# Final chunk of the attention: softmax denominators summed and spread by TensorE instead of a DRAM round trip, with a new tail for normalising, projecting and adding the residual

A Trainium2 kernel in raw Bass, reviewed for correctness before it was run.

## The reference

~~~python
import numpy as np
import jax
import jax.numpy as jnp
def _softmax(x, axis=-1):
    return jax.nn.softmax(x, axis=axis)
def _gelu(x):
    return jax.nn.gelu(x, approximate=True)
def _silu(x):
    return jax.nn.silu(x)
def _sigmoid(x):
    return jax.nn.sigmoid(x)
def _layernorm(x, axis=-1, eps=1e-05):
    m = jnp.mean(x, axis=axis, keepdims=True)
    v = jnp.var(x, axis=axis, keepdims=True)
    return (x - m) / jnp.sqrt(v + eps)
def _scatter_add(tgt, idx, src, axis=0):
    return tgt.at[idx].add(src)
def _segment_sum(src, seg, n):
    return jax.ops.segment_sum(src, seg, n)
kernel_name = 'mk_conv_preact_d2_conv_nhwc512_r4_dd1042'
def setup_inputs(seed: int=0):
    np.random.seed(seed)
    _w = jnp.asarray
    def _rec_inputs():
        import jax
        import jax.numpy as jnp
        _gk = jax.random.key(seed)
        x = -0.0002091 + 1 * jax.random.normal(jax.random.fold_in(_gk, 1), (16, 28, 28, 128), jnp.float32)
        return x
    x = _rec_inputs()
    def _L0_conv_setup():
        import jax, jax.numpy as jnp
        import numpy as np
        from jax import lax
        NUM_GROUPS = 32
        key = jax.random.key(seed)
        kx, kw = jax.random.split(key)
        B, H, Wd, Cin = (16, 28, 28, 128)
        filters = 128
        x = jax.random.normal(kx, (B, H, Wd, Cin), dtype=jnp.float32)
        W = jax.random.normal(kw, (3, 3, Cin // NUM_GROUPS, filters), dtype=jnp.float32) * 0.05
        return {'x': x, 'W': W}
    _L0_conv_all = _L0_conv_setup()
    _L0_conv_in = {k: v for k, v in _L0_conv_all.items() if k in ('W',)}
    del _L0_conv_all
    def _L1_conv_setup():
        import jax, jax.numpy as jnp
        import numpy as np
        DIM = 128
        HEADS = 16
        HEAD_DIM = DIM // HEADS
        K = 7
        R = (K - 1) // 2
        SCALE = HEAD_DIM ** (-0.5)
        key = jax.random.key(seed)
        k0, k1, k2, k3 = jax.random.split(key, 4)
        x = jax.random.normal(k0, (8, 56, 56, DIM), jnp.float32)
        w_qkv = jax.random.normal(k1, (DIM, 3 * DIM), jnp.float32) * 0.02
        b_qkv = jnp.zeros((3 * DIM,), jnp.float32)
        rpb = jax.random.normal(k2, (HEADS, 2 * K - 1, 2 * K - 1), jnp.float32) * 0.02
        w_proj = jax.random.normal(k3, (DIM, DIM), jnp.float32) * 0.02
        b_proj = jnp.zeros((DIM,), jnp.float32)
        return {'x': x, 'w_qkv': w_qkv, 'b_qkv': b_qkv, 'rpb': rpb, 'w_proj': w_proj, 'b_proj': b_proj}
    _L1_conv_all = _L1_conv_setup()
    _L1_conv_in = {k: v for k, v in _L1_conv_all.items() if k in ('w_qkv', 'b_qkv', 'rpb', 'w_proj', 'b_proj')}
    del _L1_conv_all
    return {'x': x, 'L0_conv_W': _L0_conv_in['W'], 'L1_conv_w_qkv': _L1_conv_in['w_qkv'], 'L1_conv_b_qkv': _L1_conv_in['b_qkv'], 'L1_conv_rpb': _L1_conv_in['rpb'], 'L1_conv_w_proj': _L1_conv_in['w_proj'], 'L1_conv_b_proj': _L1_conv_in['b_proj']}
def reference(x, L0_conv_W, L1_conv_w_qkv, L1_conv_b_qkv, L1_conv_rpb, L1_conv_w_proj, L1_conv_b_proj):
    import jax
    import jax.numpy as jnp
    def _L0_conv_ref(x, W):
        import jax, jax.numpy as jnp
        import numpy as np
        from jax import lax
        NUM_GROUPS = 32
        return lax.conv_general_dilated(x, W, window_strides=(1, 1), padding='SAME', dimension_numbers=('NHWC', 'HWIO', 'NHWC'), feature_group_count=NUM_GROUPS)
    def _L1_conv_ref(x, w_qkv, b_qkv, rpb, w_proj, b_proj):
        import jax, jax.numpy as jnp
        import numpy as np
        DIM = 128
        HEADS = 16
        HEAD_DIM = DIM // HEADS
        K = 7
        R = (K - 1) // 2
        SCALE = HEAD_DIM ** (-0.5)
        B, H, W, C = x.shape
        qkv = (x @ w_qkv + b_qkv).reshape(B, H, W, 3, HEADS, HEAD_DIM)
        qkv = jnp.transpose(qkv, (3, 0, 4, 1, 2, 5))
        q, k, v = (qkv[0] * SCALE, qkv[1], qkv[2])
        start_h = jnp.clip(jnp.arange(H) - R, 0, H - K)
        start_w = jnp.clip(jnp.arange(W) - R, 0, W - K)
        qi_h = jnp.arange(H)
        qi_w = jnp.arange(W)
        logits = []
        for a in range(K):
            ih = start_h + a
            bh = ih + (K - 1) - qi_h
            for b in range(K):
                iw = start_w + b
                bw = iw + (K - 1) - qi_w
                ks = k[:, :, ih][:, :, :, iw]
                bias = rpb[:, bh][:, :, bw]
                logits.append(jnp.einsum('bnhwd,bnhwd->bnhw', q, ks) + bias[None])
        logits = jnp.stack(logits, axis=-1)
        attn = jax.nn.softmax(logits, axis=-1)
        out = jnp.zeros_like(q)
        i = 0
        for a in range(K):
            ih = start_h + a
            for b in range(K):
                iw = start_w + b
                vs = v[:, :, ih][:, :, :, iw]
                out = out + attn[..., i, None] * vs
                i += 1
        out = jnp.transpose(out, (0, 2, 3, 1, 4)).reshape(B, H, W, C)
        return out @ w_proj + b_proj
    def _gn(v, G=32, eps=1e-05):
        B_, H_, W_, C_ = v.shape
        g = v.reshape(B_, H_, W_, G, C_ // G)
        m = jnp.mean(g, axis=(1, 2, 4), keepdims=True)
        s = jnp.var(g, axis=(1, 2, 4), keepdims=True)
        return ((g - m) / jnp.sqrt(s + eps)).reshape(v.shape)
    def _ln_c(v, eps=1e-06):
        m = jnp.mean(v, axis=-1, keepdims=True)
        s = jnp.var(v, axis=-1, keepdims=True)
        return (v - m) / jnp.sqrt(s + eps)
    def _ln_t(v, eps=1e-05):
        m = jnp.mean(v, axis=-1, keepdims=True)
        s = jnp.var(v, axis=-1, keepdims=True)
        return (v - m) / jnp.sqrt(s + eps)
    def _to_tokens(v):
        B_, H_, W_, C_ = v.shape
        return v.reshape(B_, H_ * W_, C_)
    def _from_tokens(t, like):
        return t.reshape(like.shape)
    x = x + _L0_conv_ref(_gn(x), L0_conv_W)
    x = x + _L1_conv_ref(_gn(x), L1_conv_w_qkv, L1_conv_b_qkv, L1_conv_rpb, L1_conv_w_proj, L1_conv_b_proj)
    return x
_drawn_inputs = setup_inputs
def setup_inputs(seed=0):
    import zlib
    import numpy as np
    out = dict(_drawn_inputs(seed))
    spreads = {'L1_conv_b_qkv': (0.0, 0.416), 'L1_conv_b_proj': (0.0, 0.1)}
    factors = {'L1_conv_w_qkv': 8.0, 'L1_conv_rpb': 8.0, 'L1_conv_w_proj': 2.697}
    for name, (base, spread) in spreads.items():
        noise = np.random.default_rng([zlib.crc32(name.encode()), seed]).standard_normal(out[name].shape)
        drawn = base * np.exp(spread * noise) if base else spread * noise
        out[name] = jnp.asarray(drawn.astype(out[name].dtype))
    for name, factor in factors.items():
        out[name] = (out[name] * factor).astype(out[name].dtype)
    return out
~~~

## The kernel before

This version passed the check below.

Parts that the change does not touch are left out, as marked.

~~~python
from contextlib import ExitStack
import concourse.bass as bass
from concourse import mybir
IMAGES, SIDE, CH = 16, 28, 128
POS = SIDE * SIDE
HEADS, HEAD_DIM = 16, 8
WIN, REACH = 7, 3
TABLE = 2 * WIN - 1
HALF = POS // 2
HALF_ROWS = SIDE // 2
NORM_GROUP = 4
PAD = SIDE + 2
PIECES, PIECE = 7, POS // 7
PATCH = 8
ROWS_OF_PATCHES = SIDE // 2
OUTER_PATCHES = 3 * ROWS_OF_PATCHES
MIDDLE_PATCHES = ROWS_OF_PATCHES // 2
PATCHES = OUTER_PATCHES + MIDDLE_PATCHES
CHUNK_Q = PATCH * PATCHES
TILES = 16
OUTER_W, MIDDLE_W, MIDDLE_COL = 16, 10, 9
OUTER_COL = (0, SIDE - OUTER_W)
STRIP = PAD * OUTER_W
MIDDLE_AT = 2 * STRIP
VALUES = MIDDLE_AT + 320
MIDDLE_FIRST, MIDDLE_ROWS = (0, 12), 19
CHUNK_KEYS = STRIP + 192
PAIRS = ((0, 1), (0, 0), (0, 2), (2, 0), (1, 1), (1, 0))
KEY_SLOTS = (slice(0, 3), slice(4, 6), slice(3, 4))
QUERY_SLOTS = (slice(1, 6, 2), slice(0, 5, 4), slice(2, 3))
HEAD_ROWS = len(PAIRS) * HEAD_DIM
PEAK_ROW = 2 * HEAD_ROWS
HEAD_PAIRS = HEADS // 2
WINDOWS = 14
GROUPS, GROUP_HEADS = 8, 2
GROUP_DIMS = GROUP_HEADS * HEAD_DIM
VALUE_COLS = GROUP_DIMS + GROUP_HEADS
X_RING = 4
OUTER_KINDS = (0, 1, 2, 12, 13)
NEG = -1.0e30
CHUNK_BANKS = 9
PATCH_KEYS = 80
BIAS_PATCHES = 25
# ... lines 44 to 60 left out
BIAS_COLS = 2 * HEADS * PATCH * (3 * len(OUTER_KINDS) + MIDDLE_PATCHES)
# ... lines 62 to 78 left out
PATCH_COL = ((0, 1, 5), (1, 5, 6))
LEFT, WHOLE, RIGHT = (0, 0, 0), (0, 1, 1), (1, 2, 6)
PATCH_SOURCES = [(r, source) for r in range(len(OUTER_KINDS)) for source in (LEFT, WHOLE, RIGHT)]
# ... lines 82 to 86 left out
SEL_OUTER = TABLE * OUTER_W
SEL_MIDDLE_FIRST = -4
SEL_MIDDLE = 24 * MIDDLE_W
SEL_COLS = 24 * SEL_OUTER + 4 * SEL_MIDDLE
TABLE_SPLIT = 7
TABLE_PARTS = (TABLE_SPLIT * TABLE, (TABLE - TABLE_SPLIT) * TABLE)
def query_of(a, n, q, j):
    r, c = divmod(q, 4)
    if n < ROWS_OF_PATCHES:
        return 2 * n + r, 16 * a + 4 * j + c
    first = middle_tile(a, n)[0] - OUTER_PATCHES
    return 2 * (MIDDLE_PATCHES * a + first + j) + r, 12 + c
def selection_at(a, n, q, j):
    row, col = query_of(a, n, q, j)
    if n < ROWS_OF_PATCHES:
        first = 2 * outer_window(n) - 1
        return (12 * a + col - 16 * a) * SEL_OUTER + (first - row + WIN - 1) * OUTER_W
    first = middle_tile(a, n)[2]
    return 24 * SEL_OUTER + (col - 12) * SEL_MIDDLE + (first - row + WIN - 1 - SEL_MIDDLE_FIRST) * MIDDLE_W
C_ID, C_GROUP, C_HEAD, C_OUT, CONSTS = 0, 128, 256, 272, 274
BF16_ONE = 0x3F80
def constants():
    import numpy as np
    c = np.zeros((128, CONSTS), np.float32)
    window = np.zeros((128, BIAS_COLS // HEADS), np.float32)
    p = np.arange(128)
    c[:, C_ID:C_ID + 128] = np.eye(128)
    c[:, C_GROUP:C_GROUP + 128] = p[:, None] // NORM_GROUP == p[None] // NORM_GROUP
    c[:, C_HEAD:C_HEAD + HEADS] = (p % HEADS)[:, None] == np.arange(HEADS)[None]
    own = np.where(p % 32 < GROUP_DIMS, p % 32 // HEAD_DIM, p % 32 - GROUP_DIMS)
    c[:, C_OUT:C_OUT + GROUP_HEADS] = own[:, None] == np.arange(GROUP_HEADS)[None]
    for a in range(2):
        for n, at, count in bias_kinds(a):
            if n < ROWS_OF_PATCHES:
                krow, kcol = 2 * outer_window(n) - 1 + p // OUTER_W, OUTER_COL[a] + p % OUTER_W
            else:
                krow, kcol = middle_tile(a, n)[2] + p // MIDDLE_W, MIDDLE_COL + p % MIDDLE_W
            for q in range(PATCH):
                for j in range(count):
                    row, col = query_of(a, n, q, j)
                    r0, c0 = (min(max(z - REACH, 0), SIDE - WIN) for z in (row, col))
                    seen = (krow >= r0) & (krow < r0 + WIN) & (kcol >= c0) & (kcol < c0 + WIN)
# ... lines 129 to 143 left out
def build(nc, x, conv_w, w_qkv, b_qkv, rpb, w_proj, b_proj, const, window, select, out):
    F32, BF16 = mybir.dt.float32, mybir.dt.bfloat16
    ALU, ACT, AX = mybir.AluOpType, mybir.ActivationFunctionType, mybir.AxisListType
    SCALE = float(HEAD_DIM) ** -0.5
    x_mid = nc.dram_tensor("x_mid", (IMAGES, CH, POS), F32, kind="Internal").ap()
    q_parts = nc.dram_tensor("q_parts", (2, 2, len(PAIRS), HEAD_DIM, 2, HEAD_PAIRS, CHUNK_Q), BF16, kind="Internal").ap()
    k_parts = nc.dram_tensor("k_parts", (2, 2, len(PAIRS), HEAD_DIM, 2, HEAD_PAIRS, CHUNK_KEYS), BF16, kind="Internal").ap()
    sums = nc.dram_tensor("sums", (2, 8, 2 * CHUNK_Q), F32, kind="Internal").ap()
    ctx = ExitStack()
    with ctx:
        CREDIT = {"weighted": 4, "scores": 1, "selected": 2,
                  "value_out": 1, "summed": 1, "normed": 1, "out_done": 1}
        def sb(name, shape, dt=F32):
            return ctx.enter_context(nc.sbuf_tensor(name, shape, dt))
        cst = sb("cst", [128, CONSTS])
        identb = sb("identb", [128, 128], BF16)
        wqkv = sb("wqkv", [128, 3 * CH])
        wqk = sb("wqk", [128, 2, CH])
        bqkv = sb("bqkv", [128, 3])
        wproj = sb("wproj", [128, 2, CH])
        bproj = sb("bproj", [128, 1])
        scratch = sb("scratch", [128, 1])
        mvs = [sb(f"mv{i}", [128, IMAGES, 2]) for i in range(2)]
        smalls = [sb(f"small{i}", [128, 7, IMAGES]) for i in range(2)]
        credits = sb("credits", [128, len(CREDIT)])
        stats = sb("stats", [128, IMAGES, 12])
        wconv = sb("wconv", [128, 9, CH])
# ... lines 171 to 173 left out
        S = sb("S", [128, 4, 512])
        VT = sb("VT", [128, 4, GROUPS, VALUE_COLS])
# ... lines 176 to 184 left out
        SEL_RING = 3
# ... lines 186 to 192 left out
        X = area[0][:, :].rearrange("p (i n) -> p i n", n=POS)
# ... lines 194 to 200 left out
        KP, QP = HEAD_PAIRS * CHUNK_KEYS // 2, HEAD_PAIRS * CHUNK_Q
# ... lines 202 to 210 left out
        V = [part(1, 8512 + i * VALUES, VALUES) for i in range(2)]
        qf = part(1, 11072, POS)
        qparts = [part(1, 11856 + i * CHUNK_Q, CHUNK_Q, BF16) for i in range(3)]
        KINDS = [(a, n, at, count) for a in range(2) for n, at, count in bias_kinds(a)]
        def turned_bias(k):
            return PS[:, VALUE + k % 2, 0:64].bitcast(BF16)
        PS = ctx.enter_context(nc.psum_tensor("PS", [128, 8, 512], F32))
        SCORE, SUM, VALUE, PEAK, MISC = 0, 2, 4, 5, 6
        ROWS_IN = 16 * 3
        s = {name: ctx.enter_context(nc.semaphore("s_" + name)) for name in (
            "misc_in", "misc_out", "rows_in0", "rows_in1", "first_in", "outer_in", "middle_in", "scores", "biased", "probs",
            "weighted", "selected", "summed", "qbd", "qbd_too", "peak_in", "peak_out", "value_in", "value_out", "lead", "rest",
            "second", "third", "k_stored", "q_stored", "sums_out", "packed_in", "recip", "recip_out", "den_in", "normed",
            "xa_in", "xr_in", "residual", "out_done", "xn_ready",
            "init", "spaces", "weights", "scratch", "warm", "cleared", "x_mid_out", "pool_loaded", "const_in", "loaded",
            "xin_in0", "xin_in1", "xin_in2", "xin_in3", "xin_turned", "xin_kept", "table_in", "table_split",
            "table_picked", "table_kept", "rounded", "turned", "placed", "dve_chain", "mean_in", "mean_sum", "var_in",
            "var_sum", "sqrt_in", "sqrt_out", "padded_ready", "conv", "conv_added", "stats_in", "stats_out", "wconv_in")}
        def wait(eng, name, k):
            k += CREDIT.get(name, 0)
            assert k >= 0, (name, k)
            eng.wait_ge(s[name], k)
        ident, group = cst[:, C_ID:C_ID + 128], cst[:, C_GROUP:C_GROUP + 128]
        MEAN, RSTD = 0, 1
        INITS, SPACES, WEIGHTS = 10, 5, 3
        SMALL_LOADS, POOL_LOADS = 16 * (3 + 2 * HEAD_DIM), 16 * (GROUPS + 2 + 1)
        MISC_FIRST, CHUNKS = 8, 2 * IMAGES
        block = ctx.enter_context(nc.Block())
        Q, KEY, VAL = range(3)
        PROJECTED = {1: (Q, 0), 3: (Q, 1), 5: (VAL, 0), 7: (VAL, 1), 26: (KEY, 0), 28: (KEY, 1)}
        MISC_PROJECT, MISC_TURN = 13, 8
        SPREAD_FROM = 10
        SPREAD = ({10: (0, 1), 11: (2,), 12: (3,), 13: (4,), 14: (8, 9, 10), 15: (11, 12, 13), 0: (14, 15)},
                  {10: (0,), 11: (1,), 12: (2,), 13: (3,), 14: (9, 10), 15: (12, 13), 0: (14, 15)})
        SPREAD_TOO = ({10: (5,), 11: (6, 7)}, {10: (4,), 11: (5,), 12: (6, 7), 14: (8,), 15: (11,)})
        SLOTS = 2 * IMAGES
        TURN_FROM = X_RING
        UNITS = 2 * len(KINDS)
        TABLE_SLOT, PATCH_SLOT = 3, 17
        FIRST_QKV = {18: (KEY, 0), 18.5: (KEY, 1), 19: (Q, 0), 19.5: (Q, 1), 20: (VAL, 0), 20.5: (VAL, 1)}
        NEXT_KEYS = {24: (KEY, 0), 24.5: (KEY, 1)}
        CHAINS = ((0, 0, None), (0, 1, 4), (0, 2, 8), (0, 3, 12), (1, 0, 15), (1, 1, 19), (1, 2, 26), (1, 3, None))
        STATS_BANK, TURN_BANK, LAST_STATS_BANK = SUM, SUM + 1, MISC + 1
        FIRST_PEAKS = {26: (0, 1, 2), 27: (3, 4, 5), 28: (6, 7, 8)}
        FIRST_SPREAD = {21: 3, 22: 3, 23: 3, 24: 4}
# ... lines 256 to 258 left out
            return TURN_BANK, TURN_BANK
        def units_at(h):
            return [u for u in range(2 * (h - TABLE_SLOT), 2 * (h - TABLE_SLOT) + 2) if 0 <= u < UNITS]
        def patches_at(h):
            return [k for k in range(2 * (h - PATCH_SLOT), 2 * (h - PATCH_SLOT) + 2) if 0 <= k < len(PATCH_SOURCES)]
        def chain_at(h, step):
            return [k for k, (_, _, at) in enumerate(CHAINS) if at is not None and at + step == h]
        def unit_bank(u):
            pair = PS[:, VALUE + 2 * (u % 2):VALUE + 2 * (u % 2) + 2, :]
            return pair.rearrange("p b n -> p (b n)").rearrange("p (q n) -> p q n", q=4)
        def spread_for(split, a, late):
            return [h for n, heads in split[1 - a if late else a].items() for h in heads if (n < SPREAD_FROM) == late]
        FIRST_BANK, RECIPROCAL, NORMALIZE, NEXT_IMAGE, RESIDUAL = 1, 14, 11, 24, 2
        MAXIMA = ((4, slice(0, 24), "first_in"), (7, slice(24, OUTER_PATCHES), "outer_in"),
                  (9, slice(OUTER_PATCHES, PATCHES), "middle_in"))
        K_PIECE, Q_PIECE = CHUNK_KEYS // 2, CHUNK_Q
        LEAD = {5: ("q", 0), 30: ("k", 0), 31: ("k", 1)}
        SECOND = {5: ("k", 0), 7: ("k", 1), 9: ("q", 0)}
        REST = {0: ("k", 0), 1: ("k", 1), 2: ("k", 2), 3: ("k", 3), 4: ("q", 0), 5: ("q", 1)}
        THIRD = {6: ("k", 0), 7: ("k", 1), 8: ("k", 2), 9: ("k", 3), 10: ("q", 0), 11: ("q", 1)}
        def ahead(which):
            return 2 if which in (KEY, "k") else 1
        def misc_order():
            order = [("qkv", 0, which, half) for which in (KEY, Q, VAL) for half in range(2)]
            order += [("qkv", 1, KEY, half) for half in range(2)]
# ... lines 284 to 296 left out
        MISC_AT = misc_order()
        def misc_project(c):
            return MISC_AT["project", c]
        def misc_qkv(i, which, half):
            return MISC_AT["qkv", i, which, half]
        def misc_turn(i, part):
# ... lines 303 to 305 left out
            return w if n == 0 or tile_of(0, n - 1)[4] != w else None
        def next_tile(c, n, by):
            return divmod(TILES * c + n + by, TILES)
        def window_for_next(c, n):
            c, n = next_tile(c, n, 1)
            w = new_window(n)
            return None if w is None or c >= CHUNKS else (c, n, WINDOWS * c + w)
        def tiles_until(w):
            c, k = divmod(w, WINDOWS)
            return TILES * c + max(n for n in range(TILES) if tile_of(0, n)[4] == k) + 1
        @block.sync
        def _(sp):
            sp.dma_start(cst[:, :], const).then_inc(s["const_in"], 16)
            for b in range(X_RING):
                sp.dma_start(xin[b], x[b].rearrange("(k p) c -> p k c", p=PIECE)).then_inc(s[f"xin_in{b}"], 16)
            sp.dma_start(wqkv[:, :], w_qkv).then_inc(s["loaded"], 16)
            sp.dma_start(bqkv[:, VAL:VAL + 1], b_qkv[CH * VAL:CH * (VAL + 1)].rearrange("(p o) -> p o", o=1)
                         ).then_inc(s["loaded"], 16)
            sp.dma_start(bproj[:, :], b_proj.rearrange("(p o) -> p o", o=1)).then_inc(s["loaded"], 16)
            def load_image(i):
                b = i % X_RING
                sp.wait_ge(s["xin_turned"], 2 * (i - X_RING + 1))
                sp.dma_start(xin[b], x[i].rearrange("(k p) c -> p k c", p=PIECE)).then_inc(s[f"xin_in{b}"], 16)
            def keep_middle(m):
                sp.wait_ge(s["conv_added"], 2 * m + 2)
                sp.dma_start(x_mid[m], X[:, m, :]).then_inc(s["x_mid_out"], 16)
                sp.wait_ge(s["x_mid_out"], 16 * (m + 1))
            def load_next(img):
                sp.dma_start(xa[:, :], x_mid[img]).then_inc(s["xa_in"], 16)
            def load_residual(img):
                sp.dma_start(xr[:, :], x_mid[img]).then_inc(s["xr_in"], 16)
            def wait_part(i, part, kind):
                halves_of_keys, all_of_it = (2, 3) if part < 2 else (4, 6)
# ... lines 339 to 358 left out
            def fill_keys(c):
                if c:
                    wait(sp, "scores", TILES * (c - 1))
                if c % 2 == 0:
                    wait(sp, "k_stored", 96 * (c // 2 + 1))
# ... lines 364 to 366 left out
            def move_maxima(c, third):
# ... lines 368 to 370 left out
                sp.dma_start(row[:, :, patches], mcol[:, patches]).then_inc(s[done], 16)
            def collect_denominators(c):
                to = sums[(c + 1) % 2]
                wait(sp, "summed", TILES * c)
                for g in range(4):
                    sp.dma_start(to[GROUP_HEADS * g:GROUP_HEADS * (g + 1), :],
                                 sel[32 * g + GROUP_DIMS:32 * g + VALUE_COLS, (c - 1) % SEL_RING, :, :, :].rearrange("p g q t -> p (g q t)")
                                 ).then_inc(s["sums_out"], 16)
            def pack_denominators(c):
                to = sums[(c + 1) % 2]
                wait(sp, "sums_out", 64 * (c + 1))
                sp.dma_start(packed[:, :], to.rearrange("h n -> (h n)").rearrange("(p n) -> p n", p=128)
                             ).then_inc(s["packed_in"], 16)
            def store_reciprocals(c):
                to = sums[(c + 1) % 2]
                wait(sp, "recip", c + 1)
                sp.dma_start(to.rearrange("h n -> (h n)").rearrange("(p n) -> p n", p=128), packed[:, :]
                             ).then_inc(s["recip_out"], 16)
            def spread_reciprocals(c):
                to = sums[(c + 1) % 2]
                wait(sp, "recip_out", 16 * (c + 1))
                wait(sp, "normed", c + 1)
                for g in range(4):
                    src = to[GROUP_HEADS * g:GROUP_HEADS * (g + 1), :].unsqueeze(1).broadcast_to([GROUP_HEADS, HEAD_DIM, 2 * CHUNK_Q])
                    sp.dma_start(den[32 * g:32 * g + GROUP_DIMS, :], src).then_inc(s["den_in"], 16)
            def store(i, img):
                wait(sp, "misc_out", misc_turn(i, 1) + 1)
                sp.dma_start(out[img].rearrange("(k p) c -> p k c", p=PIECE), ot[:, :, :]).then_inc(s["out_done"], 16)
            for i in range(X_RING, 2 * X_RING):
                load_image(i)
            for h in range(SLOTS):
# ... lines 402 to 407 left out
                if h == 18:
                    sp.wait_ge(s["xn_ready"], 1)
                    load_next(1)
                if h in (20, 22, 24):
# ... lines 412 to 421 left out
            load_residual(IMAGES - 2)
            sp.wait_ge(s["xn_ready"], 2)
            load_next(2)
            store_keys(1, 0)
# ... lines 426 to 455 left out
                        store_queries(i + 1, 0)
                    pack_denominators(c)
                    if i + 1 < IMAGES:
                        store_keys(i + 1, 2)
                    move_maxima(c + 1, 1)
                    move_maxima(c + 1, 2)
                    store(i, (i + IMAGES - 2) % IMAGES)
                    load_residual((i + IMAGES - 1) % IMAGES)
                    if i + 1 < IMAGES:
                        store_queries(i + 1, 1)
                        store_queries(i + 1, 2)
                    store_reciprocals(c)
            collect_denominators(2 * IMAGES)
            pack_denominators(2 * IMAGES)
            store_reciprocals(2 * IMAGES)
            spread_reciprocals(2 * IMAGES)
            store(IMAGES, IMAGES - 2)
            load_residual(IMAGES - 1)
            store(IMAGES + 1, IMAGES - 1)
            wait(sp, "out_done", 16 * (IMAGES + 2))
        @block.gpsimd
        def _(pool):
            nc.gpsimd.memset(wproj[:, :, :], 0.0).then_inc(s["cleared"], 1)
            for ap, value in ((padded[0], 0.0), (padded[1], 0.0), (den[:, :], 1.0)):
                nc.gpsimd.memset(ap, value).then_inc(s["cleared"], 1)
            pool.wait_ge(s["cleared"], 1)
            for tap in range(9):
                pool.dma_start(wconv[:, tap, :], conv_w[tap // 3, tap % 3].unsqueeze(0).broadcast_to([CH // NORM_GROUP, NORM_GROUP, CH])
                               ).then_inc(s["wconv_in"], 16)
            for i in range(2):
                first = TABLE_SPLIT * i
                rows = rpb[:, first:first + TABLE_PARTS[i] // TABLE, :]
                pool.dma_start(table[i], rows.rearrange("h a b -> (a b) h"), allow_slow_non_contiguous=True).then_inc(s["table_in"], 16)
            for i in range(2):
                pool.dma_start(chosen[i], select[i].bitcast(BF16)).then_inc(s["pool_loaded"], 16)
            pool.dma_start(seen, window).then_inc(s["pool_loaded"], 16)
            for g in range(GROUPS):
                pool.dma_start(wproj[32 * (g % 4):32 * (g % 4) + GROUP_DIMS, g // 4, :], w_proj[GROUP_DIMS * g:GROUP_DIMS * (g + 1), :]
                               ).then_inc(s["pool_loaded"], 16)
            nc.gpsimd.memset(yo[:, :], 0.0).then_inc(s["init"], 1)
            pool.wait_ge(s["xin_turned"], 2 * IMAGES)
            for ap in (kf, V[0], V[1]):
# ... lines 498 to 502 left out
            def add_heads(c, n):
                t0, count = tile_of(c % 2, n)[:2]
                T = TILES * c + n
# ... lines 506 to 510 left out
                nc.gpsimd.tensor_tensor(sel[:, c % SEL_RING, :, :, t0:t0 + count], m[:, :, 0], m[:, :, 1], ALU.add
                                        ).then_inc(s["summed"], 1)
            def add_residual(i):
                if i:
                    wait(pool, "misc_out", misc_project(2 * i - 1) + 1)
                wait(pool, "xr_in", 16 * (i + 1))
                nc.gpsimd.tensor_tensor(yo[:, :], yo[:, :], xr[:, :], ALU.add).then_inc(s["residual"], 1)
            def subtract_lead(i, kind, piece):
                a, h = divmod(piece, 2)
# ... lines 520 to 543 left out
            pool.wait_ge(s["table_picked"], UNITS)
            nc.gpsimd.memset(sel[:, 1:SEL_RING, :, :, :], 1.0).then_inc(s["init"], 1)
            clear_query_rows(0, 11)
            clear_query_rows(1, 15)
            pool.wait_ge(s["init"], INITS)
            for c in range(CHUNKS):
                for n in range(TILES):
                    add_heads(c, n)
                    step = n + TILES * (c % 2)
                    if step in REST and c // 2 + 1 < IMAGES:
                        subtract_lead(c // 2 + 1, *REST[step])
                    if step in THIRD and c // 2 + 1 < IMAGES:
                        subtract_second(c // 2 + 1, *THIRD[step])
                    if step == RESIDUAL:
                        add_residual(c // 2)
            for i in range(IMAGES, IMAGES + 2):
                add_residual(i)
        @block.scalar
        def _(act):
            act.wait_ge(s["scratch"], 1)
            nc.scalar.activation(scratch[:, 0:1], scratch[:, 0:1], ACT.Copy).then_inc(s["warm"], 1)
            def keep_input(i):
                for side, (first, count) in enumerate(((0, 448), (448, 336))):
                    act.wait_ge(s["xin_turned"], 2 * i + side + 1)
                    nc.scalar.activation(X[:, i, first:first + count], PS[:, turned_at(i)[side], 0:count], ACT.Copy
                                         ).then_inc(s["xin_kept"], 1)
            def root(k):
                which, q, _ = CHAINS[k]
                small = smalls[which][:, :, X_RING * q:X_RING * (q + 1)]
                act.wait_ge(s["sqrt_in"], k + 1)
                nc.scalar.activation(small[:, 4, :], small[:, 3, :], ACT.Sqrt).then_inc(s["sqrt_out"], 1)
            for which in range(2):
                of = b_qkv[CH * which:CH * (which + 1)].rearrange("(g l d o) -> d l g o", l=2, d=HEAD_DIM, o=1)
                for d in range(HEAD_DIM):
                    act.dma_start(bqkv[HEADS * d:HEADS * (d + 1), which:which + 1], of[d], allow_slow_non_contiguous=True
                                  ).then_inc(s["loaded"], 16)
            for i in range(X_RING):
                keep_input(i)
            root(0)
            act.wait_ge(s["loaded"], SMALL_LOADS)
            nc.scalar.mul(bqkv[:, 0:1], bqkv[:, 0:1], SCALE).then_inc(s["weights"], 1)
            for which in range(2):
# ... lines 586 to 588 left out
            def misc(k):
                wait(act, "misc_in", k + 1)
                return PS[:, MISC + k % 2, 0:HALF]
            def keep(dst, src, func, **kw):
                for d, p in zip(dst, src):
                    last = nc.scalar.activation(d, p, func, **kw)
                last.then_inc(s["misc_out"], 1)
            def keep_qkv(i, which, half):
                p = misc(misc_qkv(i, which, half)).rearrange("p (r c) -> p r c", c=SIDE)
                if which == Q:
# ... lines 599 to 633 left out
            def keep_lead(i, kind, a):
                if kind == "k":
                    wait(act, "misc_out", misc_qkv(i, KEY, 1) + 1)
                    dst, src = k1[i % 2][:, CHUNK_KEYS * a:CHUNK_KEYS * (a + 1)], kf[:, a, :]
                else:
                    wait(act, "misc_out", misc_qkv(i, Q, 1) + 1)
                    if i:
                        wait(act, "qbd", 2 * i)
# ... lines 642 to 669 left out
            def exponentials(c, n):
                cols = HEADS * PATCH * tile_of(c % 2, n)[1]
                wait(act, "biased", TILES * c + n + 1)
                nc.scalar.activation(S[:, n % 4, 0:cols], S[:, n % 4, 0:cols], ACT.Exp).then_inc(s["probs"], 1)
            def keep_projection(c):
# ... lines 675 to 685 left out
            def keep_turned(i, part):
                k = misc_turn(i, part)
                misc(k)
                if part == 0:
                    wait(act, "out_done", 16 * i)
                count = 4 - part
                keep([ot[:, 4 * part:4 * part + count, :]],
# ... lines 693 to 759 left out
        def _(dve):
# ... lines 761 to 837 left out
            def keep_unit(u):
                k, r = divmod(u, 2)
                a, n, at, count = KINDS[k]
                if u == 0:
                    dve.wait_ge(s["pool_loaded"], POOL_LOADS)
                dve.wait_ge(s["table_picked"], u + 1)
                to = bias[:, at:at + HEADS * PATCH * count].rearrange("p (h q t) -> p q t h", h=HEADS, q=PATCH)[:, 4 * r:4 * r + 4]
# ... lines 845 to 863 left out
            def place_patches(k):
# ... lines 865 to 870 left out
                last.then_inc(s["placed"], 1)
            def spread(c, heads):
                if heads[0] == 0:
                    if c % 2 == 0:
# ... lines 875 to 890 left out
            def add_bias(c, n):
                cols = HEADS * PATCH * tile_of(c % 2, n)[1]
                T = TILES * c + n
# ... lines 894 to 898 left out
            def select_heads(c, n):
                q = PATCH * tile_of(c % 2, n)[1]
                T = TILES * c + n
                wait(dve, "weighted", T + 1)
                wait(dve, "summed", T - 1)
                src = PS[:, SUM + n % 2, 0:4 * q].rearrange("p (g h q) -> p g h q", g=2, h=GROUP_HEADS)
                mask = cst[:, C_OUT:C_OUT + GROUP_HEADS].unsqueeze(1).unsqueeze(3).broadcast_to([128, 2, GROUP_HEADS, q])
                nc.vector.tensor_tensor(masked[:, n % 2, 0:4 * q].rearrange("p (g h q) -> p g h q", g=2, h=GROUP_HEADS), src, mask,
                                        ALU.mult).then_inc(s["selected"], 1)
            def invert(c):
                wait(dve, "packed_in", 16 * (c + 1))
                nc.vector.reciprocal(packed[:, :], packed[:, :]).then_inc(s["recip"], 1)
            def divide(c):
                wait(dve, "den_in", 64 * c)
                if c:
                    wait(dve, "misc_in", misc_project(c - 1) + 1)
                nc.vector.tensor_tensor(normed[:, :], sel[:, (c - 2) % SEL_RING, :, :, :].rearrange("p g q t -> p (g q t)"),
                                        den[:, :], ALU.mult).then_inc(s["normed"], 1)
            for i in range(X_RING):
                input_stats(i)
# ... lines 919 to 929 left out
            for h in range(SLOTS):
# ... lines 931 to 960 left out
                if h == 29:
                    nc.vector.memset(PS[:, SUM:SUM + 2, :], 0.0).then_inc(s["init"], 1)
                if h == 30:
                    spread(1, spread_for(SPREAD, 1, False))
# ... lines 965 to 971 left out
            for c in range(CHUNKS):
                for n in range(TILES):
                    if TILES * c + n + 1 < TILES * CHUNKS:
                        add_bias(*next_tile(c, n, 1))
                    if n > 1 or c:
                        select_heads(*next_tile(c, n, -2))
                    target = c + 2 if n >= SPREAD_FROM else c + 1
                    if n in SPREAD[c % 2] and target < CHUNKS:
                        spread(target, SPREAD[c % 2][n])
                    if FIRST_BANK <= n < FIRST_BANK + CHUNK_BANKS and c + 1 < CHUNKS:
                        maxima(c + 1, n - FIRST_BANK)
                    if n + TILES * (c % 2) == NEXT_IMAGE and c // 2 + 2 < IMAGES:
                        next_image(c // 2 + 2, c // 2 + 2)
                    if n == RECIPROCAL:
                        invert(c)
                    if n == NORMALIZE:
                        divide(c)
            for n in range(TILES - 2, TILES):
                select_heads(CHUNKS - 1, n)
            divide(2 * IMAGES)
            invert(2 * IMAGES)
            divide(2 * IMAGES + 1)
        @block.tensor
        def _(pe):
            mm = nc.tensor.matmul
            pe.wait_ge(s["const_in"], 16)
            def turn_input(i, side):
                if side == 0:
                    pe.wait_ge(s[f"xin_in{i % X_RING}"], 16 * (i // X_RING + 1))
                if i >= TURN_FROM:
                    pe.wait_ge(s["xin_kept"], 2 * i + side)
                elif i == 3:
                    pe.wait_ge(s["xin_kept"], 2)
                for k in (range(4), range(4, PIECES))[side]:
# ... lines 1006 to 1008 left out
            def group_sum(k, variance):
# ... lines 1010 to 1014 left out
                if k == len(CHAINS) - 1:
                    wait(pe, "misc_out", MISC_FIRST)
                if variance:
                    pe.wait_ge(s["var_in"], k + 1)
                    mm(PS[:, bank, 0:X_RING], group, smalls[which][:, 2, images], start=True, stop=True).then_inc(s["var_sum"], 1)
                else:
                    pe.wait_ge(s["mean_in"], k + 1)
                    mm(PS[:, bank, 0:X_RING], group, mvs[which][:, images, 0], start=True, stop=True).then_inc(s["mean_sum"], 1)
            def convolve(h, taps):
                m, half = divmod(h, 2)
                image = padded[m % 2].rearrange("p (r c) -> p r c", c=PAD)
                if taps[0] == 0:
                    pe.wait_ge(s["padded_ready"], m + 2 if m > 1 else 3)
                    if h > 1:
                        pe.wait_ge(s["conv_added"], h - 1)
# ... lines 1030 to 1033 left out
                if taps[-1] == 8:
                    last.then_inc(s["conv"], 1)
            def project_qkv(i, which, half):
                k = misc_qkv(i, which, half)
                if which == KEY and half == 0:
                    wait(pe, "xn_ready", i + 1)
                if k > 1:
                    wait(pe, "misc_out", k - 1)
                weights = wqk[:, which, :] if which < VAL else wqkv[:, CH * VAL:CH * (VAL + 1)]
                mm(PS[:, MISC + k % 2, 0:HALF], weights, xn[:, HALF * half:HALF * half + HALF],
                   start=True, stop=True).then_inc(s["misc_in"], 1)
            def pick_unit(u):
                k, r = divmod(u, 2)
                a, n, at, count = KINDS[k]
                if u == 0:
                    pe.wait_ge(s["table_split"], 2)
                    pe.wait_ge(s["pool_loaded"], POOL_LOADS)
                if u > 1:
                    pe.wait_ge(s["table_kept"], u - 1)
# ... lines 1053 to 1067 left out
            def turn_values(c, n, w):
                if n == 0 and c % 2 == 0:
                    wait(pe, "misc_out", misc_qkv(c // 2, VAL, 1) + 1)
                if w:
                    wait(pe, "value_out", w)
# ... lines 1073 to 1111 left out
            def weigh(c, n):
                T = TILES * c + n
# ... lines 1114 to 1124 left out
                last.then_inc(s["weighted"], 1)
            def project_out(c, g):
                k = misc_project(c)
                if g == 0:
                    wait(pe, "normed", c + 1)
                    wait(pe, "misc_out", k - 1)
                last = mm(PS[:, MISC + k % 2, 0:CHUNK_Q], wproj[:, g, :], normed[:, CHUNK_Q * g:CHUNK_Q * (g + 1)],
                          start=g == 0, stop=g == 1)
                if g:
                    last.then_inc(s["misc_in"], 1)
            def turn_image(i, part):
                k = misc_turn(i, part)
                if part == 0:
                    wait(pe, "residual", i + 1)
                wait(pe, "misc_out", k - 1)
                for p in range(4 - part):
                    at = PIECE * (4 * part + p)
                    last = nc.tensor.transpose(PS[0:PIECE, MISC + k % 2, CH * p:CH * p + CH], yo[:, at:at + PIECE], ident)
                last.then_inc(s["misc_in"], 1)
            for i in range(X_RING):
                for side in range(2):
# ... lines 1146 to 1148 left out
            for h in range(SLOTS):
# ... lines 1150 to 1159 left out
                for at in (h, h + 0.5):
                    if at in FIRST_QKV:
                        if at == min(FIRST_QKV):
                            pe.wait_ge(s["loaded"], SMALL_LOADS)
                            pe.wait_ge(s["weights"], WEIGHTS)
                            pe.wait_ge(s["table_kept"], UNITS)
# ... lines 1166 to 1200 left out
                    if FIRST_BANK <= n < FIRST_BANK + CHUNK_BANKS and c + 1 < CHUNKS:
                        patch_scores(c + 1, n - FIRST_BANK)
                    if MISC_PROJECT <= n < MISC_PROJECT + 2:
                        project_out(c, n - MISC_PROJECT)
                    step = n + TILES * (c % 2)
                    if step in PROJECTED and c // 2 + ahead(PROJECTED[step][0]) < IMAGES:
                        project_qkv(c // 2 + ahead(PROJECTED[step][0]), *PROJECTED[step])
                    if MISC_TURN <= step < MISC_TURN + 2:
                        turn_image(c // 2, step - MISC_TURN)
                    if n or c:
                        weigh(*next_tile(c, n, -1))
            weigh(CHUNKS - 1, TILES - 1)
            for part in range(2):
                turn_image(IMAGES, part)
            for c in range(2 * IMAGES, 2 * IMAGES + 2):
                for g in range(2):
                    project_out(c, g)
            for part in range(2):
                turn_image(IMAGES + 1, part)
def kernel(x, L0_conv_W, L1_conv_w_qkv, L1_conv_b_qkv, L1_conv_rpb, L1_conv_w_proj, L1_conv_b_proj):
    import numpy as np
    import concourse.bacc as bacc
    from concourse.bass_utils import run_bass_kernel_spmd
    given = {
        "x": np.ascontiguousarray(x).reshape(IMAGES, POS, CH), "conv_w": np.ascontiguousarray(L0_conv_W),
        "w_qkv": np.ascontiguousarray(L1_conv_w_qkv), "b_qkv": np.ascontiguousarray(L1_conv_b_qkv),
        "rpb": np.ascontiguousarray(L1_conv_rpb), "w_proj": np.ascontiguousarray(L1_conv_w_proj),
        "b_proj": np.ascontiguousarray(L1_conv_b_proj),
    }
    given["const"], given["window"], given["select"] = constants()
    nc = bacc.Bacc("TRN2", target_bir_lowering=False, num_devices=1)
    aps = [nc.dram_tensor(n, a.shape, mybir.dt.from_np(a.dtype), kind="ExternalInput").ap() for n, a in given.items()]
    out = nc.dram_tensor("out", (IMAGES, POS, CH), mybir.dt.float32, kind="ExternalOutput").ap()
# ... lines 1234 to 1237 left out
~~~

## The change

The tail of the kernel waited on a chain of DMAs that collected, packed, inverted and spread the last chunk's denominators through DRAM. The change multiplies the last chunk's `sel` by a constant 0/1 matrix, `sum_rows`, so that each denominator lands in PSUM on the partitions of its own head. VectorE then inverts it from PSUM, normalises into the idle `xn`, and TensorE projects from there. The last residual comes from `xa`, which already holds the last image, and the previous chunk's reciprocal is taken earlier in the last chunk.

~~~diff
--- before.py
+++ after.py
@@ -102,9 +102,9 @@
         first = 2 * outer_window(n) - 1
         return (12 * a + col - 16 * a) * SEL_OUTER + (first - row + WIN - 1) * OUTER_W
     first = middle_tile(a, n)[2]
     return 24 * SEL_OUTER + (col - 12) * SEL_MIDDLE + (first - row + WIN - 1 - SEL_MIDDLE_FIRST) * MIDDLE_W
-C_ID, C_GROUP, C_HEAD, C_OUT, CONSTS = 0, 128, 256, 272, 274
+C_ID, C_GROUP, C_HEAD, C_OUT, C_SUM, CONSTS = 0, 128, 256, 272, 274, 402
 BF16_ONE = 0x3F80
 def constants():
     import numpy as np
     c = np.zeros((128, CONSTS), np.float32)
@@ -112,8 +112,10 @@
     p = np.arange(128)
     c[:, C_ID:C_ID + 128] = np.eye(128)
     c[:, C_GROUP:C_GROUP + 128] = p[:, None] // NORM_GROUP == p[None] // NORM_GROUP
     c[:, C_HEAD:C_HEAD + HEADS] = (p % HEADS)[:, None] == np.arange(HEADS)[None]
+    spread = (p[:, None] // 32 == p[None] // 32) & (p[:, None] % 32 == GROUP_DIMS + p[None] % 32 // HEAD_DIM)
+    c[:, C_SUM:C_SUM + 128] = spread & (p[None] % 32 < GROUP_DIMS)
     own = np.where(p % 32 < GROUP_DIMS, p % 32 // HEAD_DIM, p % 32 - GROUP_DIMS)
     c[:, C_OUT:C_OUT + GROUP_HEADS] = own[:, None] == np.arange(GROUP_HEADS)[None]
     for a in range(2):
         for n, at, count in bias_kinds(a):
@@ -154,9 +156,10 @@
         CREDIT = {"weighted": 4, "scores": 1, "selected": 2,
                   "value_out": 1, "summed": 1, "normed": 1, "out_done": 1}
         def sb(name, shape, dt=F32):
             return ctx.enter_context(nc.sbuf_tensor(name, shape, dt))
-        cst = sb("cst", [128, CONSTS])
+        cst = sb("cst", [128, C_SUM])
+        sum_rows = sb("sum_rows", [128, 128])
         identb = sb("identb", [128, 128], BF16)
         wqkv = sb("wqkv", [128, 3 * CH])
         wqk = sb("wqk", [128, 2, CH])
         bqkv = sb("bqkv", [128, 3])
@@ -220,9 +223,9 @@
         s = {name: ctx.enter_context(nc.semaphore("s_" + name)) for name in (
             "misc_in", "misc_out", "rows_in0", "rows_in1", "first_in", "outer_in", "middle_in", "scores", "biased", "probs",
             "weighted", "selected", "summed", "qbd", "qbd_too", "peak_in", "peak_out", "value_in", "value_out", "lead", "rest",
             "second", "third", "k_stored", "q_stored", "sums_out", "packed_in", "recip", "recip_out", "den_in", "normed",
-            "xa_in", "xr_in", "residual", "out_done", "xn_ready",
+            "xa_in", "xr_in", "residual", "out_done", "xn_ready", "last_sums", "last_normed",
             "init", "spaces", "weights", "scratch", "warm", "cleared", "x_mid_out", "pool_loaded", "const_in", "loaded",
             "xin_in0", "xin_in1", "xin_in2", "xin_in3", "xin_turned", "xin_kept", "table_in", "table_split",
             "table_picked", "table_kept", "rounded", "turned", "placed", "dve_chain", "mean_in", "mean_sum", "var_in",
             "var_sum", "sqrt_in", "sqrt_out", "padded_ready", "conv", "conv_added", "stats_in", "stats_out", "wconv_in")}
@@ -232,9 +235,9 @@
             eng.wait_ge(s[name], k)
         ident, group = cst[:, C_ID:C_ID + 128], cst[:, C_GROUP:C_GROUP + 128]
         MEAN, RSTD = 0, 1
         INITS, SPACES, WEIGHTS = 10, 5, 3
-        SMALL_LOADS, POOL_LOADS = 16 * (3 + 2 * HEAD_DIM), 16 * (GROUPS + 2 + 1)
+        SMALL_LOADS, POOL_LOADS = 16 * (4 + 2 * HEAD_DIM), 16 * (GROUPS + 2 + 1)
         MISC_FIRST, CHUNKS = 8, 2 * IMAGES
         block = ctx.enter_context(nc.Block())
         Q, KEY, VAL = range(3)
         PROJECTED = {1: (Q, 0), 3: (Q, 1), 5: (VAL, 0), 7: (VAL, 1), 26: (KEY, 0), 28: (KEY, 1)}
@@ -267,9 +270,9 @@
             pair = PS[:, VALUE + 2 * (u % 2):VALUE + 2 * (u % 2) + 2, :]
             return pair.rearrange("p b n -> p (b n)").rearrange("p (q n) -> p q n", q=4)
         def spread_for(split, a, late):
             return [h for n, heads in split[1 - a if late else a].items() for h in heads if (n < SPREAD_FROM) == late]
-        FIRST_BANK, RECIPROCAL, NORMALIZE, NEXT_IMAGE, RESIDUAL = 1, 14, 11, 24, 2
+        FIRST_BANK, RECIPROCAL, LAST_RECIPROCAL, NORMALIZE, NEXT_IMAGE, RESIDUAL = 1, 14, 8, 11, 24, 2
         MAXIMA = ((4, slice(0, 24), "first_in"), (7, slice(24, OUTER_PATCHES), "outer_in"),
                   (9, slice(OUTER_PATCHES, PATCHES), "middle_in"))
         K_PIECE, Q_PIECE = CHUNK_KEYS // 2, CHUNK_Q
         LEAD = {5: ("q", 0), 30: ("k", 0), 31: ("k", 1)}
@@ -314,14 +317,15 @@
             c, k = divmod(w, WINDOWS)
             return TILES * c + max(n for n in range(TILES) if tile_of(0, n)[4] == k) + 1
         @block.sync
         def _(sp):
-            sp.dma_start(cst[:, :], const).then_inc(s["const_in"], 16)
+            sp.dma_start(cst[:, :], const[:, 0:C_SUM]).then_inc(s["const_in"], 16)
             for b in range(X_RING):
                 sp.dma_start(xin[b], x[b].rearrange("(k p) c -> p k c", p=PIECE)).then_inc(s[f"xin_in{b}"], 16)
             sp.dma_start(wqkv[:, :], w_qkv).then_inc(s["loaded"], 16)
             sp.dma_start(bqkv[:, VAL:VAL + 1], b_qkv[CH * VAL:CH * (VAL + 1)].rearrange("(p o) -> p o", o=1)
                          ).then_inc(s["loaded"], 16)
+            sp.dma_start(sum_rows[:, :], const[:, C_SUM:CONSTS]).then_inc(s["loaded"], 16)
             sp.dma_start(bproj[:, :], b_proj.rearrange("(p o) -> p o", o=1)).then_inc(s["loaded"], 16)
             def load_image(i):
                 b = i % X_RING
                 sp.wait_ge(s["xin_turned"], 2 * (i - X_RING + 1))
@@ -464,14 +468,9 @@
                     if i + 1 < IMAGES:
                         store_queries(i + 1, 1)
                         store_queries(i + 1, 2)
                     store_reciprocals(c)
-            collect_denominators(2 * IMAGES)
-            pack_denominators(2 * IMAGES)
-            store_reciprocals(2 * IMAGES)
-            spread_reciprocals(2 * IMAGES)
             store(IMAGES, IMAGES - 2)
-            load_residual(IMAGES - 1)
             store(IMAGES + 1, IMAGES - 1)
             wait(sp, "out_done", 16 * (IMAGES + 2))
         @block.gpsimd
         def _(pool):
@@ -555,10 +554,9 @@
                     if step in THIRD and c // 2 + 1 < IMAGES:
                         subtract_second(c // 2 + 1, *THIRD[step])
                     if step == RESIDUAL:
                         add_residual(c // 2)
-            for i in range(IMAGES, IMAGES + 2):
-                add_residual(i)
+            add_residual(IMAGES)
         @block.scalar
         def _(act):
             act.wait_ge(s["scratch"], 1)
             nc.scalar.activation(scratch[:, 0:1], scratch[:, 0:1], ACT.Copy).then_inc(s["warm"], 1)
@@ -981,17 +979,24 @@
                     if FIRST_BANK <= n < FIRST_BANK + CHUNK_BANKS and c + 1 < CHUNKS:
                         maxima(c + 1, n - FIRST_BANK)
                     if n + TILES * (c % 2) == NEXT_IMAGE and c // 2 + 2 < IMAGES:
                         next_image(c // 2 + 2, c // 2 + 2)
-                    if n == RECIPROCAL:
+                    if n == (RECIPROCAL if c + 1 < CHUNKS else LAST_RECIPROCAL):
                         invert(c)
                     if n == NORMALIZE:
                         divide(c)
             for n in range(TILES - 2, TILES):
                 select_heads(CHUNKS - 1, n)
-            divide(2 * IMAGES)
-            invert(2 * IMAGES)
-            divide(2 * IMAGES + 1)
+            divide(CHUNKS)
+            last = sel[:, (CHUNKS - 1) % SEL_RING, :, :, :].rearrange("p g q t -> p (g q t)")
+            for g in range(2):
+                half = slice(CHUNK_Q * g, CHUNK_Q * (g + 1))
+                dve.wait_ge(s["last_sums"], g + 1)
+                link(nc.vector.reciprocal(den[:, half], PS[:, SCORE + g, 0:CHUNK_Q]))
+                nc.vector.tensor_tensor(xn[:, half], last[:, half], den[:, half], ALU.mult).then_inc(s["last_normed"], 1)
+            wait(dve, "misc_out", misc_project(CHUNKS + 1) + 1)
+            wait(dve, "xa_in", 16 * IMAGES)
+            nc.vector.tensor_tensor(yo[:, :], yo[:, :], xa[:, :], ALU.add).then_inc(s["residual"], 1)
         @block.tensor
         def _(pe):
             mm = nc.tensor.matmul
             pe.wait_ge(s["const_in"], 16)
@@ -1209,13 +1214,24 @@
                         turn_image(c // 2, step - MISC_TURN)
                     if n or c:
                         weigh(*next_tile(c, n, -1))
             weigh(CHUNKS - 1, TILES - 1)
+            wait(pe, "summed", TILES * CHUNKS)
+            last = sel[:, (CHUNKS - 1) % SEL_RING, :, :, :].rearrange("p g q t -> p (g q t)")
+            for g in range(2):
+                mm(PS[:, SCORE + g, 0:CHUNK_Q], sum_rows[:, :], last[:, CHUNK_Q * g:CHUNK_Q * (g + 1)], start=True, stop=True
+                   ).then_inc(s["last_sums"], 1)
             for part in range(2):
                 turn_image(IMAGES, part)
-            for c in range(2 * IMAGES, 2 * IMAGES + 2):
-                for g in range(2):
-                    project_out(c, g)
+            for g in range(2):
+                project_out(CHUNKS, g)
+            k = misc_project(CHUNKS + 1)
+            wait(pe, "misc_out", k - 1)
+            for g in range(2):
+                pe.wait_ge(s["last_normed"], g + 1)
+                last = mm(PS[:, MISC + k % 2, 0:CHUNK_Q], wproj[:, g, :], xn[:, CHUNK_Q * g:CHUNK_Q * (g + 1)],
+                          start=g == 0, stop=g == 1)
+            last.then_inc(s["misc_in"], 1)
             for part in range(2):
                 turn_image(IMAGES + 1, part)
 def kernel(x, L0_conv_W, L1_conv_w_qkv, L1_conv_b_qkv, L1_conv_rpb, L1_conv_w_proj, L1_conv_b_proj):
     import numpy as np
~~~

## The check

The check is the build for the chip, then a run in the instruction-level simulator with its race detector on. The run must end, and the outputs must be finite and agree with the reference within bounds. The ways it can end:

A. it passes
B. a data race: two accesses to the same memory (SBUF, PSUM or DRAM) that nothing orders, a PSUM bank conflict among them
C. a semaphore race: a wait that different increments can meet, or an increment or clear that is not ordered with a wait and can change what the wait sees
D. deadlock or hang: instructions wait on each other for ever, whether the build finds the cycle, the simulator stops, or the run times out
E. NaN or inf turns up in an output or on the way
F. wrong values: finite, but they differ from the reference by more than the check allows
G. a read of memory that was never written or still holds another tile's data, or an access out of bounds
H. the build refuses the kernel: no space, an operand or instruction that the hardware rules do not allow, or a check of the builder such as low-precision accumulation
I. the chip stops the program with an error

## The review, before the run

**Values in the new tail (least trusted).** `sum_rows` is the stationary operand, so PSUM row p is the sum over k of `sum_rows[k, p] * last[k, n]`.
- The constant is 1 where k and p share a block of 32 and `k % 32 == 16 + p % 32 // 8`. It is then masked by `spread & (p[None] % 32 < GROUP_DIMS)`.
- For p % 32 in 0..15 the row is the denominator of the right head, 16 or 17. The orientation is right.
- For p % 32 in 16..31 the whole column of the constant is zero. With `start=True` the PSUM rows 16..31 of every block are therefore exactly 0.0.
- `nc.vector.reciprocal(den[:, half], PS[:, SCORE + g, 0:CHUNK_Q])` covers all 128 partitions, so 64 of them compute 1/0 = inf.
- The old path never did this. `den` was memset to 1.0, and the spread DMAs wrote only `den[32 * g:32 * g + GROUP_DIMS, :]`. The new reciprocal overwrites those protective ones.
- Next, `xn[:, half] = last * den`. Rows 16 and 17 hold positive sums, so they become inf. The `C_OUT` mask makes rows 18..31 of `sel` 0, because `own` is 2 or more there and the SUM banks were memset to 0.0. They become 0 * inf = NaN.
- The projection contracts all 128 partitions of `wproj[:, g, :]` with `xn`. The unused `wproj` rows are 0.0 from the memset, but 0 * inf and 0 * NaN are NaN, and a zero weight does not remove them.
- Every output channel of the second chunk of image 15 becomes NaN, passes through `yo`, and is stored. No later line repairs it.

**PSUM banks SCORE and SCORE+1.** Each holds 392 fp32 columns, which fits one bank. PE waits `summed` at `TILES * CHUNKS` = 512 plus credit. That follows every `select_heads`, and so every earlier `add_bias` on DVE. The two matmuls use different banks, and DVE waits `last_sums` at g + 1. Safe.

**`den`.** The last DMA into it must be `spread_reciprocals(31)`, which `divide(32)` waits for through `den_in` 64 * 32. DVE alone touches it afterwards, and `link` orders the reciprocal before the multiply. Safe.

**`xn`.** It has 784 columns, equal to 2 * CHUNK_Q. Its last PE readers are the Q and VAL projections of image 15, long before `last_sums` in PE order. PE reads the new data after `last_normed` g + 1. Safe.

**`sel`.** Chunk 31 uses slot 1, and `divide(32)` reads slot 0. Pool writes nothing to `sel` after `summed` 512. Safe.

**`residual`.** Pool gives 17 increments (0..15 plus `add_residual(IMAGES)`) and DVE gives one. `turn_image(17)` needs 18. The DVE increment follows `misc_out` of project 33, which PE issues after turn 16 has already waited for 17, so the increments cannot be confused.

**`xr_in`.** There are 1 + 16 loads left, and `add_residual(16)` needs 17. The 17th load is image 14, as required.

**`xa_in` 16 * IMAGES.** This needs loads of images 0..15. The wait on `xn_ready` 1 before `load_next(1)` suggests image 0 was loaded too, but that line is hidden. It also needs `next_image` not to write `xa`. A small doubt about a hang remains.

**`loaded`.** There are four SP loads plus 16 on ACT, matching `16 * (4 + 2 * HEAD_DIM)`. PE waits for it before the QKV work, so `sum_rows` is present.

**`LAST_RECIPROCAL` = 8.** `invert(31)` needs only pack 31, which needs chunk 30's sums. Those are selected by n = 1 of chunk 31. `invert` still runs once per chunk, and dropping `invert(32)` matches the dropped pack. Safe if the hidden SP lines guard c + 1.

**MISC order.** Turn 16, project 32, project 33, turn 17 is unchanged, with one `misc_in` for each part of a turn and one for each project. Safe.

**Space.** `sum_rows` adds 512 bytes per partition. The total is not visible, so a refusal is possible but unlikely.

Chances: A 4%, B 3%, C 1%, D 4%, E 83%, F 2%, G 1%, H 2%, I 0%.

Forecast: E

## The result

The version failed with a data race.

~~~text
RaceCondition: Single-core race (core 0)
WRITE(den) without proper synchronization with prior op READ(den) which is DVE instruction #2157, but this WRITE is only synchronized with DVE instructions through #2156.
Prior Instruction I-11618 : DVE TensorTensor wait:S[s_misc_in]>=160 out=[dt.float32@area1_set+7520:[[13032, 128], [1, 784]]] in=[dt.float32@late_set:[[3760, 128], [1, 784]], dt.float32@den_set:[[784, 128], [1, 784]]] op=AluOpType.mult  update:S[s_normed]++1
Current Instruction I-11620 : DVE Reciprocal wait:S[s_last_sums]>=1 out=[dt.float32@den_set:[[784, 128], [1, 392]]] in=[dt.float32@PS_set:[[4096, 128], [1, 392]]]  update:S[s_dve_chain]++1
~~~

## The repair

A later version passed the same check. Against the failing version:

~~~diff
--- before.py
+++ after.py
@@ -107,20 +107,20 @@
 BF16_ONE = 0x3F80
 def constants():
     import numpy as np
     c = np.zeros((128, CONSTS), np.float32)
     window = np.zeros((128, BIAS_COLS // HEADS), np.float32)
     p = np.arange(128)
     c[:, C_ID:C_ID + 128] = np.eye(128)
     c[:, C_GROUP:C_GROUP + 128] = p[:, None] // NORM_GROUP == p[None] // NORM_GROUP
     c[:, C_HEAD:C_HEAD + HEADS] = (p % HEADS)[:, None] == np.arange(HEADS)[None]
-    spread = (p[:, None] // 32 == p[None] // 32) & (p[:, None] % 32 == GROUP_DIMS + p[None] % 32 // HEAD_DIM)
-    c[:, C_SUM:C_SUM + 128] = spread & (p[None] % 32 < GROUP_DIMS)
+    head_of_row = np.where(p % 32 < GROUP_DIMS, p % 32 // HEAD_DIM, 0)
+    c[:, C_SUM:C_SUM + 128] = p[:, None] == (p // 32 * 32 + GROUP_DIMS + head_of_row)[None]
     own = np.where(p % 32 < GROUP_DIMS, p % 32 // HEAD_DIM, p % 32 - GROUP_DIMS)
     c[:, C_OUT:C_OUT + GROUP_HEADS] = own[:, None] == np.arange(GROUP_HEADS)[None]
     for a in range(2):
         for n, at, count in bias_kinds(a):
             if n < ROWS_OF_PATCHES:
                 krow, kcol = 2 * outer_window(n) - 1 + p // OUTER_W, OUTER_COL[a] + p % OUTER_W
             else:
                 krow, kcol = middle_tile(a, n)[2] + p // MIDDLE_W, MIDDLE_COL + p % MIDDLE_W
             for q in range(PATCH):
@@ -984,18 +984,19 @@
                         invert(c)
                     if n == NORMALIZE:
                         divide(c)
             for n in range(TILES - 2, TILES):
                 select_heads(CHUNKS - 1, n)
             divide(CHUNKS)
             last = sel[:, (CHUNKS - 1) % SEL_RING, :, :, :].rearrange("p g q t -> p (g q t)")
             for g in range(2):
                 half = slice(CHUNK_Q * g, CHUNK_Q * (g + 1))
+                wait(dve, "normed", CHUNKS + 1)
                 dve.wait_ge(s["last_sums"], g + 1)
                 link(nc.vector.reciprocal(den[:, half], PS[:, SCORE + g, 0:CHUNK_Q]))
                 nc.vector.tensor_tensor(xn[:, half], last[:, half], den[:, half], ALU.mult).then_inc(s["last_normed"], 1)
             wait(dve, "misc_out", misc_project(CHUNKS + 1) + 1)
             wait(dve, "xa_in", 16 * IMAGES)
             nc.vector.tensor_tensor(yo[:, :], yo[:, :], xa[:, :], ALU.add).then_inc(s["residual"], 1)
         @block.tensor
         def _(pe):
             mm = nc.tensor.matmul
~~~

## Which parts matter

Each of these was run through the same check:

- only the part of the repair at lines 116 to 117 (from `spread = (p[:, None] // 32 == p[None] // 32) & (p[:, None] % 32 == GRO`) of the failing version: failed with a data race, as before
- only the part of the repair at lines 993 to 993 (from `dve.wait_ge(s["last_sums"], g + 1)`) of the failing version: produced NaN or inf ("NonfiniteError: den has 25088 nonfinite elements, 50%")

## Why

**The fault.** In the new VectorE tail, `divide(CHUNKS)` is followed by a loop whose first arithmetic instruction overwrites `den`. `divide` multiplies a slot of `sel` by `den[:, :]`, all 784 columns, and signals `normed`. The loop then waits only for `last_sums` and issues `nc.vector.reciprocal(den[:, half], PS[:, SCORE + g, 0:CHUNK_Q])`. No wait between the two covers the completion of the multiply. This is a write after a read on one engine, and the race detector does not accept program order for it.

The message names this pair. The prior instruction is the DVE TensorTensor that reads `den_set` and updates `s_normed`. The current one is the Reciprocal that writes 392 columns of `den_set` with `wait:S[s_last_sums]>=1`.

**Why the wait on `last_sums` does not help.** PE issues the `sum_rows` matmuls after `wait(pe, "summed", TILES * CHUNKS)`. Pool signals `summed` from `add_heads`, which uses what the last `select_heads` produced. That chain reaches back to the VectorE instruction just before `divide(CHUNKS)`, and no further. The tool's numbers agree: the read is #2157, and the write is synchronised only through #2156. Pool's own wait on `selected` is among the lines left out, so that link is inferred.

**Where the order used to come from.** Before the change, in the code shown, it was SP's DMAs that rewrote `den` during the chunks. `spread_reciprocals` issued them after `wait(sp, "normed", c + 1)`. With the credit of 1, `spread_reciprocals(32)` waited for `normed` at 34: one credit plus `divide(0)` to `divide(32)`. The change deleted that call and moved the rewrite of `den` to VectorE. The wait went with the call and was not put back. `link` does not replace it: in the message the Reciprocal carries an update of `s_dve_chain`, but the only wait shown on it is `last_sums`.

**The repair.** The added line `wait(dve, "normed", CHUNKS + 1)` waits for the same 34, so `divide(CHUNKS)` must have completed before the first reciprocal. It puts back a real order and so cures the race. It stands inside the loop, and the second trip finds it already met.

The runs of the parts confirm this. With only the new constant, the race remains. With only the wait, the race is gone and the run stops on `NonfiniteError: den has 25088 nonfinite elements, 50%`.

**A second, separate fault.** The rewritten constant has nothing to do with the race. In the failing version, columns of `sum_rows` with p % 32 of 16 to 31 are all zero, so 64 rows of PSUM are 0 and their reciprocal is infinite. That is 64 × 392 = 25088 elements, half of the 128 × 392 written, which is the tool's count.

The repair gives every column exactly one 1. For the spare rows, `head_of_row` is 0, so they receive the denominator of the block's first head. Both edits are therefore needed to pass. The race is raised on the same reciprocal that would produce the infinities, and it is what the check reported first.

**Not settled.** The run with only the wait stopped at `den`, so it did not show how far the infinities would have spread towards `out`.

## On a chip

Whether the race itself does harm is not settled: the Trainium skill's VectorE page has the next operation wait until the pipe has emptied, by which time `divide` would have consumed its input, but it also says that an operation which is not held starts earlier. That page measures stale data only for a read after a write without a semaphore, not for this write after a read, and nothing shown ran it on a chip. The separate zero-column fault rests on the constant's arithmetic rather than on timing.

## The review in hindsight

The miss is in the `den` paragraph: "DVE alone touches it afterwards, and `link` orders the reciprocal before the multiply. Safe." It ordered the last DMA against `divide(32)`, and the reciprocal against the multiply after it. It did not pair the reciprocal with the read of `den` inside `divide(32)` just before it. That one engine issues both was taken as order enough.

The printed code showed otherwise. `divide` signals only `normed`, and no VectorE line shown between it and the reciprocal waits on that. The deleted `spread_reciprocals(2 * IMAGES)` contained `wait(sp, "normed", c + 1)`, exactly the guard for rewriting `den`. The `link` around the reciprocal, with `dve_chain` among the semaphores, suggests that this code orders dependent VectorE instructions by semaphore, though the definition of `link` is left out.

The infinity argument was sound: 64 zero rows give infinite reciprocals, and the run with only the wait reported 25088 nonfinite elements in `den`. It was a real second fault, but it is not what the check reported first, and B had been given 3%.

## What to carry to other kernels

When a change deletes a transfer, list the waits that go with it and ask which later write each one was guarding; here the deleted wait on `normed` protected the reuse of `den`. When the rewrite moves to the engine that last read the buffer, check that write after read too: here this race detector wanted a wait or an explicit drain even between two neighbouring VectorE instructions that conflict over a buffer. Finding one certain fault does not end the search, because another on the same instruction may be reported first. For a 0/1 matrix whose product is inverted, check that every output row receives a nonzero sum, including rows that later meet zero weights.
